# A change to a kernel

A Trainium2 kernel in raw Bass. Each change is traced through the code before it is run; then its result is given, and at the end why.

## The inputs

The reference program's inputs, by name, type and shape:

~~~text
L0_attn_x: float32 [4, 512, 256]
L0_attn_W_q: float32 [256, 256]
L0_attn_W_kv: float32 [256, 256]
L0_attn_W_o: float32 [256, 256]
L0_ffn_router_w: float32 [8, 256]
L0_ffn_w1: float32 [8, 256, 64]
L0_ffn_w2: float32 [8, 64, 256]
L0_ffn_w3: float32 [8, 256, 64]
L1_attn_Wq: float32 [256, 256]
L1_attn_bq: float32 [256]
L1_attn_Wk: float32 [256, 256]
L1_attn_bk: float32 [256]
L1_attn_Wv: float32 [256, 256]
L1_attn_bv: float32 [256]
L1_attn_Wg: float32 [256, 256]
L1_attn_bg: float32 [256]
L1_ffn_gate_w: float32 [256, 8]
L1_ffn_w1: float32 [8, 256, 1024]
L1_ffn_b1: float32 [8, 1024]
L1_ffn_w2: float32 [8, 1024, 256]
L1_ffn_b2: float32 [8, 256]
L1_ffn_wd: float32 [8, 256, 32]
L1_ffn_wu: float32 [8, 32, 256]
L1_ffn_sw1: float32 [256, 1024]
L1_ffn_sb1: float32 [1024]
L1_ffn_sw2: float32 [1024, 256]
L1_ffn_sb2: float32 [256]
L1_ffn_swd: float32 [256, 32]
L1_ffn_swu: float32 [32, 256]
~~~

## The kernel

This version passes the check below. Parts that the changes do not touch are left out, as marked.

~~~python
from contextlib import ExitStack
import numpy as np
import concourse.bass as bass
from concourse import mybir
ALU = mybir.AluOpType
ACT = mybir.ActivationFunctionType
AX = mybir.AxisListType
F32, F16, BF16, U32 = mybir.dt.float32, mybir.dt.float16, mybir.dt.bfloat16, mybir.dt.uint32
P = 128
NSEQ, SEQ, D = 4, 512, 256
T = NSEQ * SEQ
NT = T // P
TPS = SEQ // P
HT = NT // 2
KC = D // P
# ... lines 16 to 18 left out
C0 = E * FF0 // P
HID = 1024
HC = HID // P
RANK = 32
# ... lines 23 to 25 left out
WS = 64.0
LORA = 3 * RANK
# ... lines 28 to 30 left out
CHUNKS = NSEQ * C0
# ... lines 32 to 35 left out
U0, M0 = EARLY * UNITS, EARLY * TPS
U1, M1 = U0 + 2 * E * UNITS, M0 + E * ST
FINAL = ((0, 4), (4, 8), (8, 12), (12, 14), (14, 15), (15, 16))
# ... lines 39 to 47 left out
    def next(self):
        self.done += 1
        return self.trip * self.per + (self.base + self.done)
def build(nc, a, out):
    ctx = ExitStack()
    with ctx:
# ... lines 54 to 62 left out
        sqs, kvn, aq = ([big[0][:, (2 * m + c) * SEQ:(2 * m + c + 1) * SEQ] for c in range(n)]
                        for m, n in ((0, 4), (2, 2), (3, 2)))
        prods = [[big[1][:, (4 * q + m) * SEQ:(4 * q + m + 1) * SEQ] for m in range(4)] for q in range(2)]
        ffn = toks[2]
# ... lines 67 to 76 left out
        ffn0b = hlf[:, 4096:5120].bitcast(BF16).rearrange("p (c d) -> p c d", c=C0)
        hg = [hh[:, 0:C0, 0:SEQ], hlf[:, 0:C0 * SEQ].rearrange("p (c n) -> p c n", c=C0)]
        g3T = hh[:, C0:HC, :].rearrange("p c n -> p (c n)")[0:3 * E, 0:T].bitcast(BF16)
# ... lines 80 to 85 left out
        w2n = big[1][:, 0:1024].rearrange("p (c d) -> p c d", c=C0)
        eb16 = early[:, 0:2048].bitcast(BF16).rearrange("p (w c n) -> p w c n", w=2, c=C0)
# ... lines 88 to 108 left out
        wdf = big[2][:, 3456:4032].rearrange("p (k e r) -> p k e r", k=KC, e=E + 1)
        self32 = big[1][0:3 * E, 2560:3072].rearrange("p (c n) -> p c n", c=C0)
        wus = sb("wus", [LROWS, E + 1, D], F16)
        wdh = sb("wdh", [P, E + 1, KC, LORA], F16)
        wdl = sb("wdl", [P, E + 1, KC, LORA], F16)
# ... lines 114 to 128 left out
        sel = sb("sel", [3 * E, C0, P], BF16)
# ... lines 130 to 156 left out
        bank = [ctx.enter_context(nc.psum_tensor(f"bank{k}", [P, 512], F32)) for k in range(8)]
        xs_dram = nc.dram_tensor("xs_rows", (DUMP, 2 * D), F16, kind="Internal").ap()
        acc_dram = nc.dram_tensor("acc_rows", (ROWS, D), F32, kind="Internal").ap()
        def sem(name):
            return ctx.enter_context(nc.semaphore(name))
# ... lines 162 to 167 left out
        s_small_in = sem("small_in")
# ... lines 169 to 174 left out
        s_prep = sem("prep")
# ... lines 176 to 179 left out
        s_added = sem("added")
# ... lines 181 to 199 left out
        s_gate_diff = sem("gate_diff")
        s_gate_exp = sem("gate_exp")
        s_gate_parts = sem("gate_parts")
        s_gT_ready = sem("gT_ready")
        s_gT_set = sem("gT_set")
        s_proj_ready = sem("proj_ready")
        s_squares = sem("squares")
        s_summed = sem("summed")
        s_norms_ready = sem("norms_ready")
        s_log_made = sem("log_made")
# ... lines 210 to 216 stand in the diff
        s_up_ready = sem("up_ready")
        s_gate_up = sem("gate_up")
        s_silu_ready = sem("silu_ready")
        s_h_made = sem("h_made")
        s_hg_ready = sem("hg_ready")
        s_y0_ready = sem("y0_ready")
        s_y0_set = sem("y0_set")
        s_rows_hi = sem("rows_hi")
        s_rows_lo = sem("rows_lo")
        s_rows_stored = sem("rows_stored")
# ... lines 227 to 244 left out
        s_dve_link = sem("dve_link")
        s_pool_link = sem("pool_link")
# ... lines 247 to 284 left out
        def _(sp):
# ... lines 286 to 299 left out
            for b in range(NSEQ):
                sp.dma_start(x[:, b * TPS:(b + 1) * TPS, :],
# ... lines 302 to 308 left out
            for q in range(2):
                sp.dma_start(wuf[LORA + q:LORA + q + 1, :, :], a["b2"]).then_inc(s_small_in, 16)
            for q in range(3):
                sp.dma_start(wuf[q * RANK:(q + 1) * RANK, :, :],
                             a["wu"].rearrange("e r d -> r e d")).then_inc(s_small_in, 16)
            for k in range(KC):
                sp.dma_start(wdf[:, k, :, :], a["wd"][:, bass.ts(k,
                                                                 P), :].rearrange("e p r -> p e r")).then_inc(s_small_in, 16)
            sp.dma_start(w2n, kp(a["w2_0"])).then_inc(s_ffn0_in, 16)
            sp.dma_start(natural, kp(a["w13_0"])).then_inc(s_ffn0_in, 16)
            late = slice(1 + EARLY * SEQ, DUMP)
# ... lines 320 to 330 left out
            with sp.Fori(0, NSEQ) as b:
                sp.wait_ge(s_rows_lo, b + 1)
                sp.dma_start(xs_dram[bass.ds(b * SEQ + 1, SEQ), :].rearrange("(j p) d -> p j d", p=P),
                             xsp[:, bass.ts(b, TPS), :, :].rearrange("p j h d -> p j (h d)")).then_inc(s_rows_stored, 16)
# ... lines 335 to 343 left out
            def store_shared(b):
                sp.wait_ge(s_y_set, (b + 1) * TPS + free["y_set"])
                sp.dma_start(acc_rows(b * TPS, (b + 1) * TPS),
                             ffn[:, b * TPS:(b + 1) * TPS, :]).then_inc(s_shared_stored, 16)
# ... lines 348 to 362 left out
            for b in (NSEQ - 1, *range(NSEQ - 1)):
                sp.dma_start(ffn[:, b * TPS:(b + 1) * TPS, :],
                             acc_rows(b * TPS, (b + 1) * TPS)).then_inc(s_fin_in[b], 16)
# ... lines 366 to 371 left out
        def _(pool):
# ... lines 373 to 381 left out
            g.tensor_scalar(rwf[:, :, :, :], rwf[:, :, :, :], WS, None, ALU.mult).then_inc(s_pool_link, 1)
            pool.wait_ge(s_pool_link, link.next())
            g.tensor_copy(rwh, rwf[:, :, :, :]).then_inc(s_pool_link, 1)
            pool.wait_ge(s_pool_link, link.next())
            g.tensor_tensor(rwl, rwf[:, :, :, :], rwh,
                            ALU.subtract).then_inc(s_router_split, 1)
            pool.wait_ge(s_bias_in, 16)
            g.tensor_scalar(ab[:, 0:KC], ab[:, 0:KC], 1.0 / (WS * WS), None, ALU.mult)
            g.tensor_scalar(ab[:, KC:3 * KC], ab[:, KC:3 * KC], WS, None, ALU.mult).then_inc(s_bias_set, 1)
            pool.wait_ge(s_ident_in, 32)
            pool.wait_ge(s_consts_in, 7 * 16)
            g.tensor_copy(ident16[:, :], ident[:, :])
            g.tensor_copy(sel[:, :, :], self32)
# ... lines 395 to 427 stand in the diff
                pool.wait_ge(s_xn_ready, b * TPS + (NT + TPS))
                apart(pool)
                g.tensor_copy(xsp[:, seq, 0, :], xn[:, seq, :]).then_inc(s_rows_hi, 1)
                pool.wait_ge(s_rows_hi, b + 1)
                apart(pool)
                g.tensor_tensor(xsp[:, seq, 1, :], xn[:, seq, :], xsp[:, seq, 0, :],
                                ALU.subtract).then_inc(s_rows_lo, 1)
            pool.wait_ge(s_pos_copied, 1)
            g.memset(base[:, 0, :], 0.0).then_inc(s_pool_link, 1)
            pool.wait_ge(s_pool_link, link.next())
            for t in range(1, NT):
                g.tensor_tensor(base[:, t, :], base[:, t - 1, :], tot[:, t - 1, :], ALU.add).then_inc(s_pool_link, 1)
                pool.wait_ge(s_pool_link, link.next())
            posf = pos.rearrange("p t k e -> p t (k e)")
            ohf = oh[:, :, :, :].rearrange("p t k e -> p t (k e)")
            g.tensor_tensor(posf, posf, base, ALU.add).then_inc(s_pool_link, 1)
            pool.wait_ge(s_pool_link, link.next())
            g.tensor_tensor(posf, posf, ohf, ALU.mult).then_inc(s_pool_link, 1)
            pool.wait_ge(s_pool_link, link.next())
            half = E // 2
            while half > 1:
                g.tensor_tensor(pos[:, :, :, 0:half], pos[:, :, :, 0:half], pos[:, :, :, half:2 * half],
                                ALU.add).then_inc(s_pool_link, 1)
                pool.wait_ge(s_pool_link, link.next())
                half //= 2
            g.tensor_tensor(pk, pos[:, :, :, 0], pos[:, :, :, 1], ALU.add).then_inc(s_pool_link, 1)
            pool.wait_ge(s_pool_link, link.next())
            g.tensor_scalar(pk, pk, 1.0, None, ALU.subtract).then_inc(s_pk_ready, 1)
# ... lines 456 to 461 left out
            def scatter(e, q):
# ... lines 463 to 465 left out
                for c in range(ST):
                    pool.wait_ge(s_y_set, e * ST + (M0 + c + 1) + free["y_set"])
                    g.indirect_dma_start(acc_dram[:, :],
                                         bass.IndirectOffsetOnAxis(ap=row[:, c, e:e + 1], axis=0),
                                         ysb[q][:, c, :], None, compute_op=ALU.add).then_inc(s_y_added[q], 16)
# ... lines 471 to 481 left out
        def _(pe):
# ... lines 483 to 489 left out
            def transpose_xn(layer, h, between=None):
                for t in range(h * HT, (h + 1) * HT):
                    pe.wait_ge(s_xn_ready, t + layer * NT + 1)
                    pe.wait_ge(s_xT_lo, t + layer * NT + 1 - TPS + free["xT_lo"])
                    for k in range(KC):
                        last = nc.tensor.transpose(bank[t % TPS][:, k * P:(k + 1) * P], xn[:, t, k * P:(k + 1) * P],
                                                   ident[:, :])
                    last.then_inc(s_xT_ready, 1)
                    if between:
                        between(t - h * HT)
            def router(layer, k0):
                for t in range(NT):
                    dst = bank[k0][:, t * 2 * E:(t + 1) * 2 * E]
                    for k in range(KC):
                        mm(dst, tok(t, k, xTh), rwp[:, layer, k, :], start=(k == 0), stop=False)
                        last = mm(dst[:, 0:E], tok(t, k, xTl), rwh[:, layer, k, :], start=False, stop=(k == KC - 1))
# ... lines 506 to 508 left out
            def fold(g):
# ... lines 510 to 516 left out
                elif g < 3 * KC:
# ... lines 518 to 539 left out
            def norms(b, w):
                pe.wait_ge(s_summed, b * 2 + w + 1)
                mm(bank[4 + w][:, :], heads[:, :], sqs[2 * w], start=True, stop=True).then_inc(s_norms_ready, 1)
            def attend(b, h):
                pe.wait_ge(s_z_made, b + 1)
                if b > 0:
                    pe.wait_ge(s_s_set, (b - 1) * 2 + h + 1)
                for j in (2 * h, 2 * h + 1):
                    dst = bank[6 + h][:, (j % 2) * D:(j % 2 + 1) * D]
                    for m in range(3):
                        if m == 2:
                            pe.wait_ge(s_cross_ready, b + 1)
                        last = mm(dst, prods[b % 2][m][:, j * P:(j + 1) * P], cw[:, m, :], start=(m == 0), stop=(m == 2))
                last.then_inc(s_s0_ready, 1)
            def turn_gates():
                pe.wait_ge(s_gate_parts, 1)
                for b in range(NSEQ):
                    if b > 1:
                        pe.wait_ge(s_gT_set, b - 1)
                    for j in range(TPS):
                        last = nc.tensor.transpose(bank[6 + b % 2][0:3 * E, j * P:(j + 1) * P],
                                                   g3f[:, b * TPS + j, :, :].rearrange("p c e -> p (c e)"), ident[:, :])
                    last.then_inc(s_gT_ready, 1)
                pe.wait_ge(s_gT_set, NSEQ)
            def up(n):
                b, c = divmod(n, C0)
                cols = slice(b * SEQ, (b + 1) * SEQ)
# ... lines 567 to 582 left out
            def down(b, h):
                pe.wait_ge(s_hg_ready, (b + 1) * C0)
                if b > 0:
                    pe.wait_ge(s_y0_set, (b - 1) * 2 + h + 1)
                for j in (2 * h, 2 * h + 1):
                    for c in range(C0):
                        last = mm(bank[6 + h][:, (j % 2) * D:(j % 2 + 1) * D],
                                  hg[b % 2][:, c, j * P:(j + 1) * P], ffn0b[:, c, :], start=(c == 0), stop=(c == C0 - 1))
                last.then_inc(s_y0_ready, 1)
            pe.wait_ge(s_consts_in, 7 * 16)
            spectra(0)
            pe.wait_ge(s_lg_set, 1)
            norms(0, 0)
# ... lines 596 to 606 stand in the diff
            up(0)
            up(1)
            attend(NSEQ - 1, 0)
            attend(NSEQ - 1, 1)
            pe.wait_ge(s_s_set, 2 * NSEQ)
            for n in range(2, CHUNKS):
                up(n)
                if n > C0 and n % C0 in (1, 2):
                    down(n // C0 - 1, n % C0 - 1)
            for h in range(2):
# ... lines 617 to 622 left out
            pe.wait_ge(s_y0_set, 2 * NSEQ)
            def project1(b, c):
                n = b * KC + c
                for w, slot, used in ((0, c, s_k_copied), (1, 2 + c, s_kvprod), (3, 4, s_sig_ready), (2, 5, s_qg_made)):
                    pe.wait_ge(used, n + (1 if w < 2 else 2))
                    cs = slice(w * D + c * P, w * D + (c + 1) * P)
# ... lines 629 to 632 left out
            def turn_s(b, c):
# ... lines 634 to 638 left out
                for j in range(TPS):
# ... lines 640 to 668 left out
            def first_layer(n0, rhs_h, rhs_l, cols, e, w1, between=None):
                for u in range(UNITS):
                    pe.wait_ge(s_hi_ready, n0 + (u - 2) + free["hi_ready"])
                    for k in range(KC):
                        if u < HC:
                            wh, wl, m = w1[:, 0, k, u * P:(u + 1) * P], w1[:, 1, k, u * P:(u + 1) * P], P
                        else:
                            wh = wdh[:, bass.ds(e, 1), k, :].rearrange("p o r -> p (o r)")
                            wl = wdl[:, bass.ds(e, 1), k, :].rearrange("p o r -> p (o r)")
# ... lines 678 to 680 left out
                    if between:
                        between(u)
            def second_layer(m0, tiles, w2, e, units, parity):
                for c in range(tiles):
                    pe.wait_ge(s_y_set, m0 + (c - 1) + free["y_set"])
                    dst = bank[5 + parity(c)][:, 0:D]
                    ns = slice(c * P, (c + 1) * P)
# ... lines 688 to 692 left out
                    ins = mm(dst, a3[:, ns], wus[:, bass.ds(e, 1), :].rearrange("p o d -> p (o d)"),
                             start=False, stop=True)
                    ins.then_inc(s_y_ready, 1)
            def shared(b, n0, m0, w1, w2, between=None):
                first_layer(n0, lambda k: xTh[:, k, bass.ts(b, SEQ)], lambda k: xTl[:, k, bass.ts(b, SEQ)], SEQ, E,
                            w1, between)
                second_layer(m0, TPS, w2, E, lambda c: n0, lambda c: c % 2)
# ... lines 700 to 707 left out
            def expert(e, q, following):
                pe.wait_ge(s_xgT_set, e * ST + ST + free["xgT_set"])
                pe.wait_ge(s_w1_lo, e + 2)
                n0 = e * (2 * UNITS) + U0
                for h in range(2):
                    ns = slice(h * CAP, (h + 1) * CAP)
                    turn = (lambda u: turn_gathered(e + 1, 1 - q, u) if u < ST else None) if following and h == 1 else None
                    first_layer(n0 + h * UNITS, lambda k: xgT[q][:, 0, k, ns], lambda k: xgT[q][:, 1, k, ns], CAP,
                                e, w1p[q], turn)
                pe.wait_ge(s_w2_lo, e + 2)
                second_layer(e * ST + M0, ST, w2p[q], e, lambda c: n0 + (0 if (c + 1) * P <= CAP else UNITS),
                             lambda c: (q * ST + c) % 2)
            pe.wait_ge(s_w1_lo, 1)
            pe.wait_ge(s_w2_lo, 1)
            pe.wait_ge(s_prep, 3)
            pe.wait_ge(s_wu_set, 1)
            pe.wait_ge(s_pos_copied, 1)
            pe.wait_ge(s_k_copied, NSEQ * KC + free["k_copied"])
            pe.wait_ge(s_kvprod, NSEQ * KC + free["kvprod"])
            pe.wait_ge(s_sig_ready, NSEQ * KC + free["sig_ready"])
            pe.wait_ge(s_qg_made, NSEQ * KC + free["qg_made"])
            shared(0, 0, 0, w1p[1], w2p[1], lambda u: turn_s(NSEQ - 1, 1) if u == 2 else None)
            pe.wait_ge(s_te_ready, 1)
            pe.wait_ge(s_onehots, 1)
            spans = ((0, ((0, 0, P, 0),)), (1, ((0, P, 2 * P, 0),)),
                     (2, ((0, 2 * P, CAP, 0), (1, 0, P - CAP % P, CAP % P))),
                     (3, ((1, P - CAP % P, 2 * P - CAP % P, 0),)), (4, ((1, 2 * P - CAP % P, CAP, 0),)))
            for c, parts in spans:
# ... lines 736 to 741 left out
            for b in range(1, EARLY):
                shared(b, b * UNITS, b * TPS, w1p[1], w2p[1])
# ... lines 744 to 753 left out
            for n in range(NSEQ - EARLY):
                shared(n + EARLY, n * UNITS + U1, n * TPS + M1, w1p[0], w2p[0])
        @block.scalar
        def _(act):
            link = Links()
            fn = nc.scalar.activation
            def copy(dst, src, **kw):
                return fn(dst, src, ACT.Copy, **kw)
# ... lines 762 to 767 left out
            def deviations(layer, h):
                half = slice(h * HT, (h + 1) * HT)
                act.wait_ge(s_var_ready, 2 * layer + h + 1)
                fn(sd[:, half], var[:, half], ACT.Sqrt).then_inc(s_sd_ready, 1)
            def high(layer, t):
                act.wait_ge(s_xT_ready, layer * NT + t + 1)
                src = bank[t % TPS][:, 0:D].rearrange("p (k n) -> p k n", k=KC)
                if layer == 0:
                    copy(xTb[:, :, t * P:(t + 1) * P], src)
                copy(xTh[:, :, t * P:(t + 1) * P], src).then_inc(s_xT_hi, 1)
            def fold_high():
                act.wait_ge(s_fold_ready, 1)
                for k in range(KC):
                    copy(wp0[:, 0, k, :], bank[5 + k][:, :]).then_inc(s_fold_hi, 1)
                act.wait_ge(s_fold_ready, 2)
                copy(cw[:, 0, :], bank[7][:, 0:D])
                copy(cwi, bank[7][:, D:2 * D]).then_inc(s_cw_set, 1)
# ... lines 785 to 789 left out
            def norm_factors(b, w):
# ... lines 791 to 793 left out
                fn(rn[w], rn[w], ACT.Exp, scale=-0.5).then_inc(s_rn_ready, 1)
            def attention_out(b, h):
                act.wait_ge(s_s0_ready, b * 2 + h + 1)
                copy(s[:, b * TPS + 2 * h:b * TPS + 2 * h + 2, :],
                     bank[6 + h][:, :].rearrange("p (t d) -> p t d", t=2)).then_inc(s_s_set, 1)
            tables("natural_log_exp_and_others")
            for b in range(NSEQ):
                for c in range(2 * KC):
                    act.wait_ge(s_proj_ready, b * 2 * KC + c + 1)
                    fn(sqs[c], bank[c][:, :], ACT.Square).then_inc(s_squares, 1)
# ... lines 804 to 817 stand in the diff
                    fn(wut, wuf, ACT.Identity, scale=masks[0:LROWS, 0:1]).then_inc(s_wu_hi, 1)
# ... lines 819 to 824 stand in the diff
            def ffn_out(b, h):
                act.wait_ge(s_y0_ready, b * 2 + h + 1)
                fn(ffn[:, b * TPS + 2 * h:b * TPS + 2 * h + 2, :],
                   bank[6 + h][:, :].rearrange("p (t d) -> p t d", t=2), ACT.Silu).then_inc(s_y0_set, 1)
            tables("silu_and_others")
            gate_in(0)
            gate_in(1)
            for h in range(2):
                attention_out(NSEQ - 1, h)
            act.wait_ge(s_wu_set, 1)
            act.wait_ge(s_prep, 3)
            for n in range(2, CHUNKS):
                gate_in(n)
                if n > C0 and n % C0 in (2, 3):
                    ffn_out(n // C0 - 1, n % C0 - 2)
            tables("sqrt_and_others")
            deviations(1, 0)
            tables("silu_and_others")
            for h in range(2):
                ffn_out(NSEQ - 1, h)
            def split_high(n, q):
                act.wait_ge(s_stA_in, n * 16 + 32)
                copy(w1p[q][:, 0, :, :].rearrange("p k f -> p (k f)"), stA[:, :], scale=WS).then_inc(s_w1_hi, 1)
                act.wait_ge(s_stB_in, n * 16 + 16)
                copy(w2p[q][:, 0, :, :].rearrange("p k f -> p (k f)"), stB[:, :], scale=WS).then_inc(s_w2_hi, 1)
            for t in range(HT):
                high(1, t)
            def gates(b, c):
# ... lines 853 to 855 left out
                fn(kT[c], bank[c][:, :], ACT.Identity, bias=ab[:, c:c + 1],
                   scale=1.0 / (WS * WS * WS)).then_inc(s_k_copied, 1)
                act.wait_ge(s_kvq_ready, n * 4 + 3)
                act.wait_ge(s_qg_made, n - 1 + free["qg_made"])
                fn(sigT[c], bank[4][:, :], ACT.Sigmoid, bias=ab[:, 3 * KC + c:3 * KC + c + 1],
                   scale=1.0 / WS).then_inc(s_sig_ready, 1)
            def attended(b, c):
                act.wait_ge(s_s_turned, b * KC + (c + 1) + free["s_turned"])
                copy(s[:, bass.ts(b, TPS), c * P:(c + 1) * P],
                     bank[6 + c][:, :].rearrange("p (j d) -> p j d", j=TPS)).then_inc(s_s_copied, 1)
# ... lines 866 to 884 left out
            fn(gateb, lg2, ACT.Exp, scale=1.0 / WS).then_inc(s_prob_exp, 1)
            act.wait_ge(s_counts_ready, 1)
            copy(ybuf[:, 0:4 * E * NT], bank[7][:, :]).then_inc(s_pos_copied, 1)
# ... lines 888 to 894 left out
            def gelu_units(n0, col0, cols, e, between=None):
                for u in range(UNITS):
# ... lines 897 to 900 left out
                    if u < HC:
                        bias = b1[:, bass.ds(e, 1), u:u + 1].rearrange("p o c -> p (o c)")
                        fn(hf[u % 3][:, 0:cols], src[:, 0:cols], ACT.Gelu, bias=bias, scale=1.0 / WS)
                        ins = fn(hh[:, u, col0:col0 + cols], src[:, 0:cols], ACT.Gelu, bias=bias, scale=1.0 / WS)
                    else:
                        fn(hf[u % 3][0:LORA, 0:cols], src[0:LORA, 0:cols], ACT.Gelu, scale=1.0 / WS)
                        ins = fn(t16[:, 0:cols], src[0:LORA, 0:cols], ACT.Gelu, scale=1.0 / WS)
                    ins.then_inc(s_hi_ready, 1)
                    if between:
                        between(u)
            tables("gelu_and_others")
            act.wait_ge(s_b1_in, 16)
            for b in range(EARLY):
                act.wait_ge(s_y_ready, b * TPS + free["y_ready"])
# ... lines 915 to 924 left out
            for n in range(NSEQ - EARLY):
                act.wait_ge(s_y_ready, n * TPS + M1 + free["y_ready"])
                gelu_units(n * UNITS + U1, 0, SEQ, E)
            for t0, t1 in FINAL:
                if t0 < M0:
                    act.wait_ge(s_fin_in[t0 // TPS], 16)
                else:
                    act.wait_ge(s_y_set, t1 - M0 + M1 + free["y_set"])
                fn(ffn[:, t0:t1, :], ffn[:, t0:t1, :], ACT.Silu).then_inc(s_silu1, 1)
        @block.vector
        def _(dve):
            link = Links()
            v = nc.vector
# ... lines 938 to 944 stand in the diff
                                     x[:, bass.ds(b * TPS + j, 1), :].rearrange("p o d -> p (o d)"))
                ins.then_inc(s_stats_ready, 1)
            def variances(layer, h):
                half = slice(h * HT, (h + 1) * HT)
                dve.wait_ge(s_stats_ready, layer * NSEQ + (h + 1) * NSEQ // 2)
                for t in range(h * HT, (h + 1) * HT):
                    ins = v.bn_aggr(mv[:, t, :], stt[:, t, :])
                ins.then_inc(s_dve_link, 1)
                dve.wait_ge(s_dve_link, link.next())
                v.tensor_scalar(var[:, half], mv[:, half, 1], EPS, None, ALU.add).then_inc(s_var_ready, 1)
            def scales(layer, h):
                half = slice(h * HT, (h + 1) * HT)
                dve.wait_ge(s_sd_ready, 2 * layer + h + 1)
                v.reciprocal(rstd[:, half], sd[:, half]).then_inc(s_dve_link, 1)
                dve.wait_ge(s_dve_link, link.next())
            def normalise(t):
                v.tensor_scalar(xn[:, t, :], x[:, t, :], mv[:, t, 0:1], rstd[:, t:t + 1],
                                ALU.subtract, ALU.mult).then_inc(s_xn_ready, 1)
            def low(layer, t):
                dve.wait_ge(s_xT_hi, layer * NT + t + 1)
                v.tensor_tensor(xTl[:, :, t * P:(t + 1) * P],
                                bank[t % TPS][:, 0:D].rearrange("p (k n) -> p k n", k=KC),
                                xTh[:, :, t * P:(t + 1) * P], ALU.subtract).then_inc(s_xT_lo, 1)
            def bcast(m, shape):
                return m.unsqueeze(2).to_broadcast(shape)
            def logits(layer, k0):
                dve.wait_ge(s_logits_ready, layer + 1)
                parts = bank[k0][:, 0:NT * 2 * E].rearrange("p (t h e) -> p t h e", t=NT, h=2)
# ... lines 973 to 979 stand in the diff
                rev = rev8[:, :].unsqueeze(1).to_broadcast([P, NT, E])
                for k in range(2):
                    src = lg[:, :, :] if k == 0 else lg2
                    v.reduce_max(mx[:, k, :], src, axis=AX.X).then_inc(s_dve_link, 1)
                    dve.wait_ge(s_dve_link, link.next())
                    v.tensor_tensor(cand, src, bcast(mx[:, k, :], [P, NT, E]), ALU.is_equal).then_inc(s_dve_link, 1)
                    dve.wait_ge(s_dve_link, link.next())
                    v.tensor_tensor(cand, cand, rev, ALU.mult).then_inc(s_dve_link, 1)
                    dve.wait_ge(s_dve_link, link.next())
                    v.reduce_max(rk[:, k, :], cand, axis=AX.X).then_inc(s_dve_link, 1)
                    dve.wait_ge(s_dve_link, link.next())
                    v.tensor_tensor(oh[:, :, k, :], rev, bcast(rk[:, k, :], [P, NT, E]),
                                    ALU.is_equal).then_inc(s_dve_link, 1)
                    dve.wait_ge(s_dve_link, link.next())
# ... lines 994 to 999 stand in the diff
            variances(0, 0)
            scales(0, 0)
            for i in range(HT + 2):
                if i < HT:
                    normalise(i)
                if i in (4, 7):
                    statistics((i - 4) // 3 + 2, 0)
                if i > 1:
                    low(0, i - 2)
            variances(0, 1)
            scales(0, 1)
            for i in range(HT, NT + 2):
                if i < NT:
                    normalise(i)
                if i > HT + 1:
                    low(0, i - 2)
            dve.wait_ge(s_fold_hi, 2)
            for k in range(KC):
                v.tensor_tensor(wp0[:, 1, k, :], bank[5 + k][:, :], wp0[:, 0, k, :],
                                ALU.subtract).then_inc(s_fold_lo, 1)
            def summed(b, w):
# ... lines 1021 to 1026 stand in the diff
                ins.then_inc(s_spectra, 1)
            def cumulated(b):
                dve.wait_ge(s_spectra, b * 2 + 1)
                for c in range(KC):
# ... lines 1031 to 1046 stand in the diff
                dve.wait_ge(s_dve_link, link.next())
                v.reciprocal(gt[:, 2, :], gt[:, 2, :]).then_inc(s_dve_link, 1)
                dve.wait_ge(s_dve_link, link.next())
                v.tensor_tensor(gt[:, 3, :], gt[:, 3, :], gt[:, 2, :], ALU.mult).then_inc(s_dve_link, 1)
                v.tensor_tensor(gate, oh[:, :, 0, :], bcast(gt[:, 2, :], [P, NT, E]), ALU.mult)
                dve.wait_ge(s_dve_link, link.next())
                v.tensor_tensor(gateb, oh[:, :, 1, :], bcast(gt[:, 3, :], [P, NT, E]),
                                ALU.mult).then_inc(s_dve_link, 1)
                dve.wait_ge(s_dve_link, link.next())
                v.tensor_tensor(gate, gate, gateb, ALU.add).then_inc(s_dve_link, 1)
                dve.wait_ge(s_dve_link, link.next())
                for c in range(3):
                    v.tensor_copy(g3[:, :, c, :], gate).then_inc(s_dve_link, 1)
                    dve.wait_ge(s_dve_link, link.next())
                    ins = v.tensor_copy(g3f[:, :, c, :], g3[:, :, c, :])
                    if c < 2:
                        ins.then_inc(s_dve_link, 1)
                        dve.wait_ge(s_dve_link, link.next())
                        v.tensor_tensor(gate, gate, g3f[:, :, c, :], ALU.subtract).then_inc(s_dve_link, 1)
# ... lines 1066 to 1097 stand in the diff
                v.tensor_tensor(h0[:, n % C0, :], silub[:, n % C0, :], bank[2 + n % 2][:, :],
                                ALU.mult).then_inc(s_h_made, 1)
            def gated(n):
                b, c = divmod(n, C0)
                if b > 1:
                    dve.wait_ge(s_y0_ready, (b - 1) * 2)
                dve.wait_ge(s_gate_up, n + 1)
                dve.wait_ge(s_h_made, n + 1)
                v.tensor_tensor(hg[b % 2][:, c, :], h0[:, c, :], bank[4 + n % 2][:, :],
                                ALU.mult).then_inc(s_hg_ready, 1)
            for n in range(CHUNKS + 1):
                if n < CHUNKS:
# ... lines 1110 to 1118 stand in the diff
                if i < HT:
                    normalise(i)
                if i > 1:
                    low(1, i - 2)
            def attention(b, c):
                n = b * KC + c
                dve.wait_ge(s_kvq_ready, n * 4 + 2)
                dve.wait_ge(s_k_copied, n + 1 + free["k_copied"])
                v.scalar_tensor_tensor(kvT[c], bank[2 + c][:, :], ab[:, KC + c:KC + c + 1], kT[c],
                                       ALU.add, ALU.mult).then_inc(s_kvprod, 1)
                dve.wait_ge(s_kvprod, n + 1 + free["kvprod"])
                v.tensor_tensor_scan(kvT[c], ones[:, 0:1].to_broadcast([P, SEQ]), kvT[c], 0.0,
                                     ALU.mult, ALU.add).then_inc(s_dve_link, 1)
                dve.wait_ge(s_kvq_ready, n * 4 + 4)
                dve.wait_ge(s_sig_ready, n + 1 + free["sig_ready"])
                dve.wait_ge(s_s_turned, n - 1 + free["s_turned"])
                v.scalar_tensor_tensor(sT[c], bank[5][:, :], ab[:, 2 * KC + c:2 * KC + c + 1], sigT[c],
                                       ALU.add, ALU.mult).then_inc(s_qg_made, 1)
# ... lines 1137 to 1150 stand in the diff
            scales(1, 1)
            for t in range(HT, HT + TPS):
                normalise(t)
            attention(0, 1)
            for t in range(HT + TPS, NT):
                normalise(t)
            attention(1, 0)
            attention(1, 1)
            for t in range(HT, NT):
                low(1, t)
            logits(1, 4)
            top2(1)
            ohf = oh[:, :, :, :].rearrange("p t k e -> p t (k e)")
            v.tensor_tensor(lg2, lg[:, :, :], bcast(mx[:, 0, :], [P, NT, E]), ALU.subtract).then_inc(s_prob_sub, 1)
            def choices():
# ... lines 1166 to 1168 left out
                v.tensor_reduce(gt[:, 0, :], gateb, AX.X, ALU.add).then_inc(s_dve_link, 1)
# ... lines 1170 to 1174 left out
                v.tensor_reduce(gt[:, 1, :], cand, AX.X, ALU.add).then_inc(s_dve_link, 1)
# ... lines 1176 to 1178 left out
                v.tensor_scalar(pws.rearrange("p t k -> p k t"), pw[:, :, :], WS, None,
# ... lines 1180 to 1183 left out
                v.tensor_tensor(pwl, pws, pwh, ALU.subtract).then_inc(s_dve_link, 1)
                dve.wait_ge(s_dve_link, link.next())
                for n, part in ((1, pwh), (2, pwl)):
                    ins = v.tensor_tensor(te[:, :, :, n * E:(n + 1) * E], oh[:, :, :, :],
                                          part.unsqueeze(3).to_broadcast([P, NT, 2, E]), ALU.mult)
                ins.then_inc(s_te_ready, 1)
            def low1(n, q):
                dve.wait_ge(s_w1_hi, n + 1)
                v.scalar_tensor_tensor(w1p[q][:, 1, :, :].rearrange("p k f -> p (k f)"), stA[:, :], WS,
                                       w1p[q][:, 0, :, :].rearrange("p k f -> p (k f)"),
                                       ALU.mult, ALU.subtract).then_inc(s_w1_lo, 1)
            def low2(n, q):
                dve.wait_ge(s_w2_hi, n + 1)
                v.scalar_tensor_tensor(w2p[q][:, 1, :, :].rearrange("p k f -> p (k f)"), stB[:, :], WS,
                                       w2p[q][:, 0, :, :].rearrange("p k f -> p (k f)"),
                                       ALU.mult, ALU.subtract).then_inc(s_w2_lo, 1)
# ... lines 1200 to 1208 left out
            def split_units(n0, col0, cols, between=None):
                for u in range(UNITS):
                    dve.wait_ge(s_hi_ready, n0 + (u + 1) + free["hi_ready"])
                    if u < HC:
                        ins = v.tensor_tensor(hl[:, u, col0:col0 + cols], hf[u % 3][:, 0:cols],
                                              hh[:, u, col0:col0 + cols], ALU.subtract)
                    else:
# ... lines 1216 to 1218 left out
                        ins = v.tensor_tensor(a3[0:LORA, col0:col0 + cols], hf[u % 3][0:LORA, 0:cols], tm[:, 0:cols],
                                              ALU.subtract)
                    ins.then_inc(s_hf_split, 1)
                    if between:
                        between(u)
# ... lines 1224 to 1227 left out
            def shared_out(b, c, added):
                t = b * TPS + c
                dve.wait_ge(s_y_ready, (t if not added else t - M0 + M1) + 1 + free["y_ready"])
                if added:
                    ins = v.scalar_tensor_tensor(ffn[:, t, :], bank[5 + c % 2][:, 0:D], 0.2 / WS, ffn[:, t, :],
                                                 ALU.mult, ALU.add)
                else:
                    ins = v.tensor_scalar(ffn[:, t, :], bank[5 + c % 2][:, 0:D], 0.2 / WS, None, ALU.mult)
                ins.then_inc(s_y_set, 1)
                return ins
            def slots(u):
                if u < HC:
                    for t in (2 * u, 2 * u + 1):
                        for k in range(2):
                            ins = v.tensor_scalar(onehot[:, t, k, :], iota[:, :], pk[:, t, k:k + 1], None, ALU.is_equal)
                    if u == HC - 1:
                        ins.then_inc(s_onehots, 1)
# ... lines 1245 to 1247 left out
            for c in range(TPS):
# ... lines 1249 to 1254 left out
            v.tensor_scalar(ws[:, :, :], found[:, :, 2 * E:3 * E], 1.0 / (WS * WS), None,
                            ALU.mult).then_inc(s_dve_link, 1)
            dve.wait_ge(s_dve_link, link.next())
            v.tensor_tensor(row[:, :, :], found[:, :, 0:E], rowf[:, :, :], ALU.add)
            v.scalar_tensor_tensor(ws[:, :, :], found[:, :, E:2 * E], 1.0 / (WS * WS), ws[:, :, :],
                                   ALU.mult, ALU.add).then_inc(s_idx_set, 1)
# ... lines 1261 to 1268 left out
            for b in range(2, EARLY):
                split_units(b * UNITS, 0, SEQ)
                for c in range(TPS):
# ... lines 1272 to 1274 left out
            def expert(e, q, following):
                for h in range(2):
                    turn = (lambda u: turned(e + 1, 1 - q, u) if u < ST else None) if following and h == 1 else None
# ... lines 1278 to 1293 left out
            def final(n):
                seq = slice(*FINAL[n])
                dve.wait_ge(s_silu1, n + 1)
                v.tensor_tensor(ffn[:, seq, :], ffn[:, seq, :], s[:, seq, :], ALU.mult).then_inc(s_dve_link, 1)
                dve.wait_ge(s_dve_link, link.next())
                v.tensor_tensor(x[:, seq, :], x[:, seq, :], ffn[:, seq, :], ALU.add).then_inc(s_out_ready, 1)
            split_units(U1, 0, SEQ)
            dve.wait_ge(s_fin_in[NSEQ - 1], 16)
            for c in range(TPS):
                shared_out(3, c, True)
                if c < TPS - 1:
# ... lines 1305 to 1307 left out
def constants():
# ... lines 1309 to 1327 left out
    masks[RANK:2 * RANK, 0] = WS
    masks[LORA + 1, 0] = WS
    masks[2 * RANK:LORA, 2] = 1.0
    masks[:NH, 1] = 1.0
    masks[NH:, 3] = -1.0
    sel = np.zeros((3 * E, C0, P), np.float32)
    for r in range(3 * E):
        for c in range(C0):
# ... lines 1336 to 1377 left out
~~~

## The check

Each version is built for the chip and then run in the instruction-level simulator with its race detector on. The run must end, and the outputs must be finite and agree with the reference within bounds. A version can fail by a data race, a semaphore race, a deadlock, NaN or inf, wrong values, a read of memory that it has not written, or a refusal by the build. The simulator fills memory that was never written with NaN and refuses most reads of bytes that still belong to an earlier tile.

## Change 1, to the kernel above

~~~diff
--- before.py
+++ after.py
@@ -210,7 +210,8 @@
         s_rn_ready = sem("rn_ready")
         s_spectra = sem("spectra")
         s_z_made = sem("z_made")
-        s_cross_made = sem("cross_made")
+        s_wd_hi = sem("wd_hi")
+        s_wd_lo = sem("wd_lo")
         s_cross_ready = sem("cross_ready")
         s_s0_ready = sem("s0_ready")
         s_s_set = sem("s_set")
@@ -395,33 +396,6 @@
             pool.wait_ge(s_ffn0_in, 32)
             g.tensor_copy(ffn0b, w2n).then_inc(s_prep, 1)
             g.tensor_copy(ffn0, natural).then_inc(s_prep, 1)
-            def crossed(b):
-                pool.wait_ge(s_cross_made, b + 1)
-                u, w = prods[b % 2][2:4]
-                g.tensor_tensor(u, u, w, ALU.add).then_inc(s_cross_ready, 1)
-            crossed(0)
-            pool.wait_ge(s_small_in, 16 * 7)
-            g.tensor_scalar(wdf, wdf, WS, None, ALU.mult).then_inc(s_pool_link, 1)
-            pool.wait_ge(s_pool_link, link.next())
-            for k in range(KC):
-                for r in range(3):
-                    ins = g.tensor_copy(wdh[:, :, k, r * RANK:(r + 1) * RANK], wdf[:, k, :, :])
-            ins.then_inc(s_pool_link, 1)
-            crossed(1)
-            pool.wait_ge(s_pool_link, link.next())
-            for k in range(KC):
-                for r in range(3):
-                    rs = slice(r * RANK, (r + 1) * RANK)
-                    ins = g.tensor_tensor(wdl[:, :, k, rs], wdf[:, k, :, :], wdh[:, :, k, rs], ALU.subtract)
-            ins.then_inc(s_prep, 1)
-            crossed(2)
-            crossed(3)
-            for b in range(NSEQ - 1):
-                seq = slice(b * TPS, (b + 1) * TPS)
-                pool.wait_ge(s_y0_set, 2 * (b + 1))
-                g.tensor_tensor(ffn[:, seq, :], ffn[:, seq, :], s[:, seq, :], ALU.mult).then_inc(s_pool_link, 1)
-                pool.wait_ge(s_pool_link, link.next())
-                g.tensor_tensor(x[:, seq, :], x[:, seq, :], ffn[:, seq, :], ALU.add).then_inc(s_added, 1)
             pool.wait_ge(s_hg_ready, CHUNKS)
             with pool.Fori(0, NSEQ) as b:
                 seq = bass.ts(b, TPS)
@@ -596,11 +570,12 @@
             norms(0, 1)
             for b in range(1, NSEQ):
                 spectra(b)
-                if b == 1:
+                if b == 2:
+                    pe.wait_ge(s_s_set, 2)
                     turn_gates()
                 norms(b, 0)
+                norms(b, 1)
                 attend(b - 1, 0)
-                norms(b, 1)
                 attend(b - 1, 1)
             pe.wait_ge(s_prep, 2)
             pe.wait_ge(s_spectra, 2 * NSEQ)
@@ -804,14 +779,15 @@
                 if b == 0:
                     act.wait_ge(s_gate_diff, 1)
                     fn(gt[:, 3, :], gt[:, 0, :], ACT.Exp, scale=1.0 / WS).then_inc(s_gate_exp, 1)
-                if b == 1:
+                if b == 2:
                     for i in range(NSEQ):
                         act.wait_ge(s_gT_ready, i + 1)
                         copy(g3T[:, i * SEQ:(i + 1) * SEQ], bank[6 + i % 2][0:3 * E, :]).then_inc(s_gT_set, 1)
                 for w in range(2):
                     norm_factors(b, w)
-                    if b > 0:
-                        attention_out(b - 1, w)
+                if b > 0:
+                    for h in range(2):
+                        attention_out(b - 1, h)
                 if b == 0:
                     act.wait_ge(s_small_in, 16 * 7)
                     act.wait_ge(s_ident_in, 32)
@@ -819,6 +795,16 @@
                 if b == 1:
                     act.wait_ge(s_stA_in, 16)
                     copy(wa1[:, 0, :, :].rearrange("p k f -> p (k f)"), stA[:, :], scale=WS).then_inc(s_wa_hi, 1)
+                    for k in range(KC):
+                        for r in range(3):
+                            ins = copy(wdh[:, :, k, r * RANK:(r + 1) * RANK], wdf[:, k, :, :], scale=WS)
+                    ins.then_inc(s_wd_hi, 1)
+                if b == 3:
+                    act.wait_ge(s_wd_lo, 1)
+                    for k in range(KC):
+                        for r in range(1, 3):
+                            ins = copy(wdl[:, :, k, r * RANK:(r + 1) * RANK], wdl[:, :, k, 0:RANK])
+                    ins.then_inc(s_prep, 1)
             def gate_in(n):
                 act.wait_ge(s_up_ready, 2 * n + 1)
                 fn(silub[:, n % C0, :], bank[n % 2][:, :], ACT.Silu).then_inc(s_silu_ready, 1)
@@ -938,7 +924,7 @@
             def statistics(b, layer):
                 if layer == 0:
                     dve.wait_ge(s_x_in[b], 16)
-                elif b < NSEQ - 1:
+                else:
                     dve.wait_ge(s_added, b + 1)
                 for j in range(TPS):
                     ins = v.bn_stats(stt[:, bass.ds(b * TPS + j, 1), :].rearrange("p o c -> p (o c)"),
@@ -973,7 +959,7 @@
                 v.tensor_copy(lg[:, :, :], parts[:, :, 0, :]).then_inc(s_dve_link, 1)
                 dve.wait_ge(s_dve_link, link.next())
                 v.tensor_tensor(lg[:, :, :], lg[:, :, :], parts[:, :, 1, :], ALU.add).then_inc(s_lg_set, 1)
-            def top2(layer):
+            def top2(layer, between=None):
                 dve.wait_ge(s_lg_set, layer + 1)
                 if layer == 0:
                     dve.wait_ge(s_consts_in, 7 * 16)
@@ -994,6 +980,8 @@
                     if k == 0:
                         v.scalar_tensor_tensor(lg2, oh[:, :, 0, :], -3.0e38, lg[:, :, :], ALU.mult,
                                                ALU.add).then_inc(s_dve_link, 1)
+                        if between:
+                            between()
                         dve.wait_ge(s_dve_link, link.next())
             statistics(0, 0)
             statistics(1, 0)
@@ -1021,6 +1009,8 @@
                 dve.wait_ge(s_squares, b * 2 * KC + 2 * w + 2)
                 v.tensor_tensor(sqs[2 * w], sqs[2 * w], sqs[2 * w + 1], ALU.add).then_inc(s_summed, 1)
             def scaled(b, w):
+                if b > 0:
+                    dve.wait_ge(s_z_made, b)
                 dve.wait_ge(s_rn_ready, b * 2 + w + 1)
                 for c in range(KC):
                     ins = v.tensor_tensor((kvn, aq)[w][c], bank[2 * w + c][:, :], rn[w], ALU.mult)
@@ -1031,16 +1021,21 @@
                     ins = v.tensor_tensor_scan(kvn[c], ones[:, 0:1].to_broadcast([P, SEQ]), kvn[c], 0.0,
                                                ALU.mult, ALU.add)
                 ins.then_inc(s_dve_link, 1)
-            def products(b):
+                return link.next()
+            def products(b, scanned, following):
                 if b > 1:
                     dve.wait_ge(s_s0_ready, (b - 2) * 2 + 2)
                 dve.wait_ge(s_spectra, b * 2 + 2)
-                dve.wait_ge(s_dve_link, link.next())
+                dve.wait_ge(s_dve_link, scanned)
                 u = prods[b % 2]
                 v.tensor_tensor(u[2], aq[0], kvn[1], ALU.mult)
-                v.tensor_tensor(u[3], aq[1], kvn[0], ALU.mult).then_inc(s_cross_made, 1)
+                v.tensor_tensor(u[3], aq[1], kvn[0], ALU.mult).then_inc(s_dve_link, 1)
                 v.tensor_tensor(u[0], aq[0], kvn[0], ALU.mult)
+                if following:
+                    summed(b + 1, 1)
                 v.tensor_tensor(u[1], aq[1], kvn[1], ALU.mult).then_inc(s_z_made, 1)
+                dve.wait_ge(s_dve_link, link.next())
+                v.tensor_tensor(u[2], u[2], u[3], ALU.add).then_inc(s_cross_ready, 1)
             def gates():
                 dve.wait_ge(s_gate_exp, 1)
                 v.tensor_scalar(gt[:, 2, :], gt[:, 3, :], 1.0, None, ALU.add).then_inc(s_dve_link, 1)
@@ -1066,32 +1061,45 @@
                         dve.wait_ge(s_dve_link, link.next())
                 ins.then_inc(s_gate_parts, 1)
             logits(0, 4)
-            top2(0)
+            top2(0, lambda: summed(0, 0))
             v.tensor_tensor(gt[:, 0, :], mx[:, 1, :], mx[:, 0, :], ALU.subtract).then_inc(s_gate_diff, 1)
+            summed(0, 1)
             dve.wait_ge(s_cw_set, 1)
             v.tensor_scalar(cw[:, 1, :], cw[:, 0, :], masks[:, 3:4], None, ALU.mult).then_inc(s_dve_link, 1)
             v.tensor_scalar(cw[:, 2, :], cwi, masks[:, 3:4], -1.0, ALU.mult, ALU.mult)
             dve.wait_ge(s_dve_link, link.next())
             v.scalar_tensor_tensor(cw[:, 1, :], cwi, masks[:, 1:2], cw[:, 1, :], ALU.mult, ALU.add)
             for b in range(NSEQ):
-                summed(b, 0)
-                summed(b, 1)
+                scaled(b, 0)
+                scaled(b, 1)
+                scanned = cumulated(b)
+                if b < NSEQ - 1:
+                    summed(b + 1, 0)
+                if b == 0:
+                    dve.wait_ge(s_prep, 1)
+                products(b, scanned, b < NSEQ - 1)
                 if b == 0:
                     gates()
-                scaled(b, 0)
-                cumulated(b)
-                scaled(b, 1)
-                if b == 0:
-                    dve.wait_ge(s_prep, 1)
-                products(b)
-                if b == 0:
+                if b == 1:
                     dve.wait_ge(s_wu_hi, 1)
                     v.scalar_tensor_tensor(wus[:, :, :], wuf, WS, wut, ALU.mult, ALU.subtract).then_inc(s_wu_set, 1)
-                if b == 1:
+                    dve.wait_ge(s_wd_hi, 1)
+                    for k in range(KC):
+                        ins = v.scalar_tensor_tensor(wdl[:, :, k, 0:RANK], wdf[:, k, :, :], WS, wdh[:, :, k, 0:RANK],
+                                                     ALU.mult, ALU.subtract)
+                    ins.then_inc(s_wd_lo, 1)
+                if b == 2:
                     dve.wait_ge(s_wa_hi, 1)
                     v.scalar_tensor_tensor(wa1[:, 1, :, :].rearrange("p k f -> p (k f)"), stA[:, :], WS,
                                            wa1[:, 0, :, :].rearrange("p k f -> p (k f)"),
                                            ALU.mult, ALU.subtract).then_inc(s_wa_split, 1)
+            def weighted(b, first):
+                seq = slice(b * TPS, (b + 1) * TPS)
+                if first:
+                    dve.wait_ge(s_y0_set, 2 * (b + 1))
+                    v.tensor_tensor(ffn[:, seq, :], ffn[:, seq, :], s[:, seq, :], ALU.mult).then_inc(s_dve_link, 1)
+                else:
+                    v.tensor_tensor(x[:, seq, :], x[:, seq, :], ffn[:, seq, :], ALU.add).then_inc(s_added, 1)
             def inner(n):
                 dve.wait_ge(s_silu_ready, n + 1)
                 dve.wait_ge(s_up_ready, 2 * n + 2)
@@ -1110,9 +1118,13 @@
                     inner(n)
                 if n > 0:
                     gated(n - 1)
-                if n == 3 * C0 - 1:
-                    statistics(0, 1)
-            statistics(1, 1)
+                if n % C0 == 1 and n > 2 * C0:
+                    weighted(n // C0 - 2, True)
+                if n % C0 == 2 and n > 2 * C0:
+                    dve.wait_ge(s_dve_link, link.next())
+                    weighted(n // C0 - 2, False)
+                if n % C0 == 3 and n > 2 * C0:
+                    statistics(n // C0 - 2, 1)
             variances(1, 0)
             scales(1, 0)
             for i in range(HT + 2):
@@ -1137,14 +1149,12 @@
                 dve.wait_ge(s_dve_link, link.next())
                 dve.wait_ge(s_qg_made, n + 1 + free["qg_made"])
                 v.tensor_tensor(sT[c], sT[c], kvT[c], ALU.mult).then_inc(s_sT_made, 1)
-            seq = slice((NSEQ - 1) * TPS, NT)
-            dve.wait_ge(s_y0_set, 2 * NSEQ)
-            v.tensor_tensor(ffn[:, seq, :], ffn[:, seq, :], s[:, seq, :], ALU.mult).then_inc(s_dve_link, 1)
-            statistics(2, 1)
-            dve.wait_ge(s_dve_link, link.next())
-            v.tensor_tensor(x[:, seq, :], x[:, seq, :], ffn[:, seq, :], ALU.add).then_inc(s_dve_link, 1)
-            dve.wait_ge(s_dve_link, link.next())
-            statistics(3, 1)
+            for b in (2, 3):
+                weighted(b, True)
+                dve.wait_ge(s_dve_link, link.next())
+                weighted(b, False)
+            for b in (2, 3):
+                statistics(b, 1)
             variances(1, 1)
             dve.wait_ge(s_bias_set, 1)
             attention(0, 0)
~~~

### Trace

1. Hunks in order.
 - Semaphores: `cross_made` goes; `wd_hi` and `wd_lo` come.
 - Pool loses `crossed`, the `wdf`/`wdh`/`wdl` work with the third `s_prep` increment, and the `ffn`/`x` updates with `s_added`.
 - PE: `turn_gates` moves to b == 2 behind `s_s_set` 2; both `norms` precede both `attend` (banks 4 to 7).
 - ACT: gT copies move to b == 2; `attention_out` follows both norm factors; it builds `wdh` at b == 1 and copies parts 1 and 2 of `wdl` at b == 3, incrementing `s_prep`.
 - DVE: `statistics` always waits on `s_added`; `top2` gets `between`; `scaled` waits on `s_z_made`; `products` makes the cross sum; `gates` moves later; `wdl` part 0 is made at b == 1; `weighted` replaces the Pool block.

2. Does `link` still count correctly in `top2`? The `lg2` instruction increments `s_dve_link`, `summed(0, 0)` increments only `s_summed`, then `link.next()` waits for the `lg2` increment. `summed(0, 0)` needs `s_squares` 2, which ACT supplies from `spectra(0)`, issued by PE before its `s_lg_set` wait. ACT's `s_gate_diff` wait comes after all four squares. No cycle arises.

3. `products`: `cumulated` returns its count, say v. `wait_ge(s_dve_link, scanned)` waits for v, the `u[3]` product makes v+1, and `link.next()` before the sum waits for v+1. VectorE is a strict FIFO by the Trainium skill, so the earlier `u[2]` product is finished too. The sum increments `s_cross_ready`, which `attend` awaits as b+1 at m == 2. The RAW chain is complete.

4. Could `scaled(b, ·)` overwrite `kvn` or `aq` too early? `s_z_made` b is incremented by the `u[1]` product of b-1, the last reader of these two. For b = 1 the wait is 1, for b = 3 it is 3. `prods[b % 2]` reuse at b = 2 waits `s_s0_ready` 2, at b = 3 waits 4: both halves of `attend(b-2)`. Covered.

5. Deadlock in the reordered loop, first trip b = 1: PE needs `s_summed` 4 for `norms(1, 1)`. DVE issues `summed(1, 1)` inside `products(0)`, after `s_squares` 8, which ACT makes from `spectra(1)`. PE then runs `attend(0)`, ACT makes `s_s_set` 2. At b = 2 PE has issued `spectra(2)`, waits for 2, then `s_gate_parts`; DVE runs `gates` after `products(0)`, needing only `s_gate_exp`. ACT finishes squares(2), then copies gT. At b = 3, `summed(3, 1)` sits in `products(2)`, whose `s_s0_ready` 2 came at b = 1. The loop ends.

6. Banks 6 and 7: `attend(0)` wrote them, `s_s_set` 2 says ACT has read them, `turn_gates` writes them, and its last line waits `s_gT_set` 4 before `attend(1)`. Bank 4+w for `norms(b, w)`: the squares of b follow `norm_factors(b-1, w)` on ACT. No bank conflict is seen.

7. `wdh` and `wdl`: ACT waited `s_small_in` 112 (7 DMAs: 2 + 3 + 2) at b == 0, so raw `wdf` is present. The copy with `scale=WS` replaces the in-place Pool scaling, and DVE applies `WS` itself. Shapes are [128, 9, 32] throughout. DVE writes part 0 after `s_wd_hi`; ACT reads it after `s_wd_lo` and writes parts 1 and 2. Values and order of the data agree.

8. `weighted`: with C0 = 4 the loop runs n = 0 to 16. At n = 9 b = 0 waits `s_y0_set` 2; ACT issues those at n = 6 and 7, needing `s_hg_ready` 4 from `gated(3)` at n = 4. n = 10 adds, n = 11 takes statistics with `s_added` 1. n = 13 to 15 do b = 1 (`s_y0_set` 4). The tail does b = 2 and 3 with 6 and 8, `s_added` reaching 4, and `s_stats_ready` 8 for `variances(1, 1)`. `link` has no other user between n = 9 and n = 10. Counts close.

9. What did the removed third `s_prep` increment rely on? Before, all three came from Pool: `ffn0b`, `ffn0`, then `wdl`, so each wait had a fixed meaning. Now Pool gives two and ACT gives one. DVE waits 1 before `products(0)`; ACT's increment lies behind `s_wd_lo`, made by DVE after that wait, so 1 can only be met by Pool.

10. `pe.wait_ge(s_prep, 2)` stands after the loop and guards `up`, which comes after Pool's conversion `g.tensor_copy(ffn0, natural)`. Can ACT's increment meet it in place of Pool's second? ACT's chain at b == 3 is `attention_out(2, 1)`, then `s_wd_lo` 1, then the copies and the increment. `s_wd_lo` implies Pool's first increment through DVE's `s_prep` 1. Pool's second, on the `ffn0` copy, is awaited by no printed line on that chain: ACT's waits are squares, gates, norms, `s_small_in`, `s_ident_in`, `s_stA_in`, `s_wd_lo`. PE reaches its wait right after `attend(2, 1)`, while ACT's increment follows the evacuation of that same attend, so the increment is not ordered after the wait either. The value 2 can thus be Pool 1 + ACT 1, or Pool 2.

11. Does something else order it? `s_spectra` 8 on PE depends on DVE and ACT only. The SP lines 320 to 330 are left out; a wait there on `s_prep` 2 before loading `stA` would order it, since ACT waits on `s_stA_in`. `natural`'s location is left out as well, so this cannot be taken as given. The later waits for 3 require all three increments and are unambiguous.

12. Weighing: loop order, links, banks and values all close. What stays open is the wait for 2 on `s_prep`, now fed by two engines with no printed order between Pool's second increment and ACT's. In time Pool would normally be far ahead, so values would come out right, but an ordering detector should object. The forecast is a semaphore race on `s_prep`, with the left-out SP lines as the main way it could be closed.

Verdict before the run: it fails with a semaphore race (chance of passing: 36 in 100).

### Result

The version failed with a semaphore race.

~~~text
SemaphoreRace: Activation (I-4065) increments semaphore 116:prep from 2 to 3 and is not ordered after PE (I-973)'s wait for it >= 2, which can be met by Pool (I-229) (incremented it to 2) and also by this update: on hardware the wait may pass after either.
~~~

## Trying a fix

Steps 9 to 11 found this fault. Activation I-4065 is the `s_prep` increment at b == 3, PE I-973 is `pe.wait_ge(s_prep, 2)`, and Pool I-229 is the `ffn0` copy's increment. One cure is that ACT observes Pool's two increments before adding its own; no printed sibling wait needs another mend.

~~~diff
--- before.py
+++ after.py
@@ -802,4 +802,5 @@
                 if b == 3:
                     act.wait_ge(s_wd_lo, 1)
+                    act.wait_ge(s_prep, 2)
                     for k in range(KC):
                         for r in range(1, 3):
~~~

ACT's increment now follows both Pool increments, which are the ones PE's wait for 2 counts, so it cannot stand in for either. The total stays 3, and Pool's copies need no printed ACT result from the loop, so no cycle is seen. The open risk is an overlap of `natural`, whose place is left out: the removed Pool `crossed` calls formerly ordered its read before later attention work, and a data race could show next. Chance of passing: 80 in 100.

The patched version passed the check.

The run confirms that ACT's wait for 2 closes the race and hides no second fault that the check finds; the patched version was not run on a chip. It cures the fault: the third increment now follows both of Pool's. It gives up the overlap of ACT's `wdl` copies with Pool's `ffn0` copy. A wait for 2 on DVE before `s_wd_lo` is incremented would give the same order.

## Why change 1 failed

The settled rule for a wait for at least a count decides the case: an increment that the wait did not count is safe when it is ordered after the wait, or after the increments that the wait counted. Before the change Pool made all three `s_prep` increments in its own program order, so the third came after the two that PE counted.

In the simulated run Pool had reached 2 first. On a chip, the Trainium skill's page "Trainium Architecture — The Big Picture" says engines run in parallel and synchronize only through semaphores, so PE could pass before Pool's `ffn0` copy ended and read it early; not run.

The trace in hindsight. The forecast was right. Step 10 decided it, by finding that 2 "can thus be Pool 1 + ACT 1, or Pool 2". Step 9 correctly cleared DVE's wait for 1. Step 11 left open whether lines 320 to 330 order ACT through `s_stA_in`. The result settles that: either order, after PE's wait or after Pool's second increment, would have made ACT's increment safe, so the left-out lines supply neither. The patched version adds the second of these orders and passes.

Three side remarks are inexact and do not touch the verdict. In step 1, `statistics` waits on `s_added` for every b only in layer 1; layer 0 still waits on `s_x_in[b]`. In step 10, ACT waits on `s_proj_ready` and increments `s_squares`, and the list leaves out `s_s0_ready`. In step 11, `s_spectra` 8 depends on more than DVE and ACT: PE's `norms` feed it, and DVE's wait for `s_prep` 1 puts Pool's first increment before it. None of these orders Pool's second increment before ACT's.

To carry over. When one of several increments of a counting semaphore moves to another engine, list every wait below the final count and check whether the moved increment can stand in for one of the remaining engine's, ordered neither after the wait nor after the increments that the wait counts.
